# Reordering of the late part of each pipeline trip on the PE, ACT and DVE queues (attention epilogue, mixer output, feed-forward evacuation, query/key normalisation)

A Trainium2 kernel in raw Bass, reviewed for correctness before it was run.

## The reference

~~~python
import numpy as np
import jax
import jax.numpy as jnp
def _softmax(x, axis=-1):
    return jax.nn.softmax(x, axis=axis)
def _gelu(x):
    return jax.nn.gelu(x, approximate=True)
def _silu(x):
    return jax.nn.silu(x)
def _sigmoid(x):
    return jax.nn.sigmoid(x)
def _layernorm(x, axis=-1, eps=1e-05):
    m = jnp.mean(x, axis=axis, keepdims=True)
    v = jnp.var(x, axis=axis, keepdims=True)
    return (x - m) / jnp.sqrt(v + eps)
def _scatter_add(tgt, idx, src, axis=0):
    return tgt.at[idx].add(src)
def _segment_sum(src, seg, n):
    return jax.ops.segment_sum(src, seg, n)
kernel_name = 'mk_decoder_postln_d1_seqx_r8_268561'
def setup_inputs(seed: int=0):
    np.random.seed(seed)
    _w = jnp.asarray
    def _rec_inputs():
        import jax
        import jax.numpy as jnp
        _rk = jax.random.key(seed)
        x = 0.000341 + 1 * jax.random.normal(jax.random.fold_in(_rk, 1), (16, 128, 256), jnp.float32)
        _lenS = 128 - jax.random.randint(jax.random.fold_in(_rk, 7), (16,), 0, max(1, 128 // 4) + 1, jnp.int32)
        _lenS2 = 128 - jax.random.randint(jax.random.fold_in(_rk, 8), (16,), 0, max(1, 128 // 4) + 1, jnp.int32)
        _ctx_2048P = jax.random.normal(jax.random.fold_in(_rk, 11), (16, 16, 256), jnp.float32)
        _ctx_2048c = jax.random.dirichlet(jax.random.fold_in(_rk, 511), 0.3 * jnp.ones((16,), jnp.float32), (16, 128))
        _ctx_2048t = jnp.einsum('bsk,bkd->bsd', _ctx_2048c, _ctx_2048P)
        _ctx_2048t = _ctx_2048t * jax.lax.rsqrt(jnp.mean(jnp.square(_ctx_2048t)) + 1e-12) * 0.953939
        ctx_2048 = -1.47943e-05 + 1.00017 * (_ctx_2048t + 0.3 * jax.random.normal(jax.random.fold_in(_rk, 611), (16, 128, 256), jnp.float32))
        return (x, ctx_2048)
    x, ctx_2048 = _rec_inputs()
    def _L0_attn_setup():
        import jax, jax.numpy as jnp
        import numpy as np
        B, S, D = (2, 256, 256)
        H, KVH = (16, 4)
        HD = D // H
        KVD = KVH * HD
        BASE = 10000.0
        EPS = 1.1920929e-07
        def _rms_norm(t):
            return t * jax.lax.rsqrt(jnp.mean(t * t, axis=-1, keepdims=True) + EPS)
        def _rope_tables(s, dtype):
            inv_freq = 1.0 / BASE ** (jnp.arange(0, HD, 2, dtype=jnp.float32) / HD)
            t = jnp.arange(s, dtype=jnp.float32)
            freqs = jnp.outer(t, inv_freq)
            cos = jnp.cos(freqs)[None, None].astype(dtype)
            sin = jnp.sin(freqs)[None, None].astype(dtype)
            return (cos, sin)
        def _apply_rope(t, cos, sin):
            half = t.shape[-1] // 2
            t1, t2 = (t[..., :half], t[..., half:])
            return jnp.concatenate([t1 * cos + t2 * sin, -t1 * sin + t2 * cos], axis=-1)
        key = jax.random.key(seed)
        ks = jax.random.split(key, 9)
        sd = 1.0 / np.sqrt(D)
        x = jax.random.normal(ks[0], (B, S, D), jnp.float32)
        Wq = jax.random.normal(ks[1], (D, D), jnp.float32) * sd
        bq = jnp.zeros((D,), jnp.float32)
        Wk = jax.random.normal(ks[2], (KVD, D), jnp.float32) * sd
        bk = jnp.zeros((KVD,), jnp.float32)
        Wv = jax.random.normal(ks[3], (KVD, D), jnp.float32) * sd
        bv = jnp.zeros((KVD,), jnp.float32)
        Wo = jax.random.normal(ks[4], (D, D), jnp.float32) * sd
        bo = jnp.zeros((D,), jnp.float32)
        q_gain = jnp.ones((H,), jnp.float32)
        return {'x': x, 'Wq': Wq, 'bq': bq, 'Wk': Wk, 'bk': bk, 'Wv': Wv, 'bv': bv, 'Wo': Wo, 'bo': bo, 'q_gain': q_gain}
    _L0_attn_all = _L0_attn_setup()
    _L0_attn_in = {k: v for k, v in _L0_attn_all.items() if k in ('Wq', 'bq', 'Wk', 'bk', 'Wv', 'bv', 'Wo', 'bo', 'q_gain')}
    del _L0_attn_all
    def _L0_xattn_setup():
        import jax, jax.numpy as jnp
        import numpy as np
        def _wkv(time_decay, time_first, k, v):
            w = -jnp.exp(time_decay)
            u = time_first
            B, T, C = k.shape
            aa = jnp.zeros((B, C), dtype=k.dtype)
            bb = jnp.zeros((B, C), dtype=k.dtype)
            pp = jnp.full((B, C), -1e+38, dtype=k.dtype)
            def step(carry, kv_t):
                aa, bb, pp = carry
                kt, vt = kv_t
                ww = u + kt
                q = jnp.maximum(pp, ww)
                e1 = jnp.exp(pp - q)
                e2 = jnp.exp(ww - q)
                y_t = (e1 * aa + e2 * vt) / (e1 * bb + e2)
                ww2 = pp + w
                q2 = jnp.maximum(ww2, kt)
                e1b = jnp.exp(ww2 - q2)
                e2b = jnp.exp(kt - q2)
                new_carry = (e1b * aa + e2b * vt, e1b * bb + e2b, q2)
                return (new_carry, y_t)
            ks = jnp.transpose(k, (1, 0, 2))
            vs = jnp.transpose(v, (1, 0, 2))
            _, ys = jax.lax.scan(step, (aa, bb, pp), (ks, vs))
            return jnp.transpose(ys, (1, 0, 2))
        key = jax.random.key(seed)
        k1, k2, k3, k4 = jax.random.split(key, 4)
        B, T, C = (8, 128, 256)
        return {'batch_size': B, 'seq_len': T, 'embedding_dim': C, 'time_decay': jax.random.normal(k1, (C,), dtype=jnp.float32), 'time_first': jax.random.normal(k2, (C,), dtype=jnp.float32), 'k': jax.random.normal(k3, (B, T, C), dtype=jnp.float32), 'v': jax.random.normal(k4, (B, T, C), dtype=jnp.float32)}
    _L0_xattn_all = _L0_xattn_setup()
    _L0_xattn_in = {k: v for k, v in _L0_xattn_all.items() if k in ('time_decay', 'time_first')}
    del _L0_xattn_all
    def _L0_ffn_setup():
        import jax, jax.numpy as jnp
        import numpy as np
        @jax.custom_vjp
        def ste_sign(x):
            return jnp.sign(x)
        def _ste_fwd(x):
            return (jnp.sign(x), None)
        def _ste_bwd(_, g):
            return (g,)
        ste_sign.defvjp(_ste_fwd, _ste_bwd)
        D_MODEL = 256
        D_HIDDEN = 1024
        key = jax.random.key(seed)
        k_x, k_up, k_dn = jax.random.split(key, 3)
        x = jax.random.normal(k_x, (2, 256, D_MODEL), dtype=jnp.float32)
        up_weight = jax.random.normal(k_up, (D_HIDDEN, D_MODEL), dtype=jnp.float32) * 0.02
        down_weight = jax.random.normal(k_dn, (D_MODEL, D_HIDDEN), dtype=jnp.float32) * 0.02
        up_scale = jnp.ones((D_HIDDEN,), dtype=jnp.float32)
        down_scale = jnp.ones((D_MODEL,), dtype=jnp.float32)
        output_scale = jnp.ones((1,), dtype=jnp.float32)
        return {'x': x, 'up_weight': up_weight, 'down_weight': down_weight, 'up_scale': up_scale, 'down_scale': down_scale, 'output_scale': output_scale}
    _L0_ffn_all = _L0_ffn_setup()
    _L0_ffn_in = {k: v for k, v in _L0_ffn_all.items() if k in ('up_weight', 'down_weight', 'up_scale', 'down_scale', 'output_scale')}
    del _L0_ffn_all
    return {'x': x, 'ctx_2048': ctx_2048, 'L0_attn_Wq': _L0_attn_in['Wq'], 'L0_attn_bq': _L0_attn_in['bq'], 'L0_attn_Wk': _L0_attn_in['Wk'], 'L0_attn_bk': _L0_attn_in['bk'], 'L0_attn_Wv': _L0_attn_in['Wv'], 'L0_attn_bv': _L0_attn_in['bv'], 'L0_attn_Wo': _L0_attn_in['Wo'], 'L0_attn_bo': _L0_attn_in['bo'], 'L0_attn_q_gain': _L0_attn_in['q_gain'], 'L0_xattn_time_decay': _L0_xattn_in['time_decay'], 'L0_xattn_time_first': _L0_xattn_in['time_first'], 'L0_ffn_up_weight': _L0_ffn_in['up_weight'], 'L0_ffn_down_weight': _L0_ffn_in['down_weight'], 'L0_ffn_up_scale': _L0_ffn_in['up_scale'], 'L0_ffn_down_scale': _L0_ffn_in['down_scale'], 'L0_ffn_output_scale': _L0_ffn_in['output_scale']}
def reference(x, ctx_2048, L0_attn_Wq, L0_attn_bq, L0_attn_Wk, L0_attn_bk, L0_attn_Wv, L0_attn_bv, L0_attn_Wo, L0_attn_bo, L0_attn_q_gain, L0_xattn_time_decay, L0_xattn_time_first, L0_ffn_up_weight, L0_ffn_down_weight, L0_ffn_up_scale, L0_ffn_down_scale, L0_ffn_output_scale):
    import jax
    import jax.numpy as jnp
    def _L0_attn_ref(x, Wq, bq, Wk, bk, Wv, bv, Wo, bo, q_gain):
        import jax, jax.numpy as jnp
        import numpy as np
        B, S, D = (2, 256, 256)
        H, KVH = (16, 4)
        HD = D // H
        KVD = KVH * HD
        BASE = 10000.0
        EPS = 1.1920929e-07
        def _rms_norm(t):
            return t * jax.lax.rsqrt(jnp.mean(t * t, axis=-1, keepdims=True) + EPS)
        def _rope_tables(s, dtype):
            inv_freq = 1.0 / BASE ** (jnp.arange(0, HD, 2, dtype=jnp.float32) / HD)
            t = jnp.arange(s, dtype=jnp.float32)
            freqs = jnp.outer(t, inv_freq)
            cos = jnp.cos(freqs)[None, None].astype(dtype)
            sin = jnp.sin(freqs)[None, None].astype(dtype)
            return (cos, sin)
        def _apply_rope(t, cos, sin):
            half = t.shape[-1] // 2
            t1, t2 = (t[..., :half], t[..., half:])
            return jnp.concatenate([t1 * cos + t2 * sin, -t1 * sin + t2 * cos], axis=-1)
        b, s, d = x.shape
        q = (jnp.einsum('bsd,ed->bse', x, Wq) + bq).reshape(b, s, H, HD).transpose(0, 2, 1, 3)
        k = (jnp.einsum('bsd,ed->bse', x, Wk) + bk).reshape(b, s, KVH, HD).transpose(0, 2, 1, 3)
        v = (jnp.einsum('bsd,ed->bse', x, Wv) + bv).reshape(b, s, KVH, HD).transpose(0, 2, 1, 3)
        q = _rms_norm(q)
        k = _rms_norm(k)
        cos, sin = _rope_tables(s, q.dtype)
        q = _apply_rope(q, cos, sin)
        k = _apply_rope(k, cos, sin)
        q = q * q_gain[None, :, None, None]
        rep = H // KVH
        k = jnp.repeat(k, rep, axis=1)
        v = jnp.repeat(v, rep, axis=1)
        scale = HD ** (-0.5)
        attn = jnp.einsum('bhqd,bhkd->bhqk', q * scale, k)
        causal = jnp.tril(jnp.ones((s, s), dtype=bool))
        attn = jnp.where(causal[None, None], attn, -jnp.inf)
        attn = jax.nn.softmax(attn, axis=-1)
        out = jnp.einsum('bhqk,bhkd->bqhd', attn, v).reshape(b, s, d)
        return jnp.einsum('bsd,ed->bse', out, Wo) + bo
    def _L0_xattn_ref(batch_size, seq_len, embedding_dim, time_decay, time_first, k, v):
        import jax, jax.numpy as jnp
        import numpy as np
        def _wkv(time_decay, time_first, k, v):
            w = -jnp.exp(time_decay)
            u = time_first
            B, T, C = k.shape
            aa = jnp.zeros((B, C), dtype=k.dtype)
            bb = jnp.zeros((B, C), dtype=k.dtype)
            pp = jnp.full((B, C), -1e+38, dtype=k.dtype)
            def step(carry, kv_t):
                aa, bb, pp = carry
                kt, vt = kv_t
                ww = u + kt
                q = jnp.maximum(pp, ww)
                e1 = jnp.exp(pp - q)
                e2 = jnp.exp(ww - q)
                y_t = (e1 * aa + e2 * vt) / (e1 * bb + e2)
                ww2 = pp + w
                q2 = jnp.maximum(ww2, kt)
                e1b = jnp.exp(ww2 - q2)
                e2b = jnp.exp(kt - q2)
                new_carry = (e1b * aa + e2b * vt, e1b * bb + e2b, q2)
                return (new_carry, y_t)
            ks = jnp.transpose(k, (1, 0, 2))
            vs = jnp.transpose(v, (1, 0, 2))
            _, ys = jax.lax.scan(step, (aa, bb, pp), (ks, vs))
            return jnp.transpose(ys, (1, 0, 2))
        assert seq_len <= 128
        return _wkv(time_decay, time_first, k, v)
    def _L0_ffn_ref(x, up_weight, down_weight, up_scale, down_scale, output_scale):
        import jax, jax.numpy as jnp
        import numpy as np
        @jax.custom_vjp
        def ste_sign(x):
            return jnp.sign(x)
        def _ste_fwd(x):
            return (jnp.sign(x), None)
        def _ste_bwd(_, g):
            return (g,)
        ste_sign.defvjp(_ste_fwd, _ste_bwd)
        D_MODEL = 256
        D_HIDDEN = 1024
        up_w = ste_sign(up_weight)
        down_w = ste_sign(down_weight)
        hidden = jnp.einsum('bsd,hd->bsh', x, up_w) * up_scale
        hidden = jax.nn.relu(hidden)
        out = jnp.einsum('bsh,dh->bsd', hidden, down_w) * down_scale
        return out * output_scale
    x = _layernorm(x + _L0_attn_ref(x, L0_attn_Wq, L0_attn_bq, L0_attn_Wk, L0_attn_bk, L0_attn_Wv, L0_attn_bv, L0_attn_Wo, L0_attn_bo, L0_attn_q_gain), axis=-1)
    x = _layernorm(x + _L0_xattn_ref(16, 128, 256, L0_xattn_time_decay, L0_xattn_time_first, x, ctx_2048), axis=-1)
    x = _layernorm(x + _L0_ffn_ref(x, L0_ffn_up_weight, L0_ffn_down_weight, L0_ffn_up_scale, L0_ffn_down_scale, L0_ffn_output_scale), axis=-1)
    return x
_drawn_inputs = setup_inputs
def setup_inputs(seed=0):
    import zlib
    import numpy as np
    out = dict(_drawn_inputs(seed))
    spreads = {'L0_attn_bq': (0.0, 0.471),
     'L0_attn_bk': (0.0, 0.634),
     'L0_attn_bv': (0.0, 0.1),
     'L0_attn_bo': (0.0, 0.1),
     'L0_attn_q_gain': (1.0, 0.2),
     'L0_ffn_up_scale': (1.0, 0.2),
     'L0_ffn_down_scale': (1.0, 0.2)}
    factors = {}
    for name, (base, spread) in spreads.items():
        noise = np.random.default_rng([zlib.crc32(name.encode()), seed]).standard_normal(out[name].shape)
        drawn = base * np.exp(spread * noise) if base else spread * noise
        out[name] = jnp.asarray(drawn.astype(out[name].dtype))
    for name, factor in factors.items():
        out[name] = (out[name] * factor).astype(out[name].dtype)
    return out
~~~

## The kernel before

This version passed the check below.

Parts that the change does not touch are left out, as marked.

~~~python
from contextlib import ExitStack
import numpy as np
import concourse.bass as bass
from concourse import mybir
ALU = mybir.AluOpType
ACT = mybir.ActivationFunctionType
F32 = mybir.dt.float32
F16 = mybir.dt.float16
BF16 = mybir.dt.bfloat16
I32 = mybir.dt.int32
AX_X = mybir.AxisListType.X
B, S, D = 16, 128, 256
H, KVH = 16, 4
HD = D // H
KVD = KVH * HD
NQK = H + KVH
DFF = 1024
T = 2
PAIRS = B // T
NC = D // 128
NJ = DFF // 128
E = D + 2 * KVD
REP = H // KVH
VW = 32
MASKED = -1e30
BLOCKS = NQK // 2
QBLOCKS = H // 2
RMS_EPS = 1.1920929e-07
LN_EPS = 1e-5
LN_MAX = float(D) ** 0.5
GAIN_LIMIT = 16.0
DEPTH = 4
PEELED = DEPTH + 1
# ... lines 34 to 37 left out
def build(nc, x, xT, ctxT, wqkv, bqkv, gains, wo, bo, decay_in, first_in, up, down, up_s, down_s, out_s,
          rope_cos, rope_sin, ident_in, out):
    with ExitStack() as ctx:
        def sb(name, shape, dt=F32):
            return ctx.enter_context(nc.sbuf_tensor(name, shape, dt))
        def sem(name):
            return ctx.enter_context(nc.semaphore(name))
        bank = [ctx.enter_context(nc.psum_tensor(f"bank{n}", [128, 512], F32)) for n in range(8)]
# ... lines 46 to 87 left out
        v_sb = sb("v_sb", [128, T, KVH, VW])
        sq = sb("sq", [128, T * NQK, HD])
        ssum = sb("ssum", [128, T * NQK])
        msq = sb("msq", [128, T * NQK])
        lnms = sb("lnms", [128, T * NQK])
        y0 = sb("y0", [128, T * NQK])
        ysq = sb("ysq", [128, T * NQK])
        vy = sb("vy", [128, T * NQK])
        ny0 = sb("ny0", [128, T * NQK])
        rscale = sb("rscale", [128, T * NQK])
        rope_a = sb("rope_a", [128, T * NQK, HD])
        rope_b = sb("rope_b", [128, T * NQK, HD])
        rot = sb("rot", [128, T * NQK, HD])
        qn = sb("qn", [128, T * NQK, HD])
        stack = sb("stack", [128, T, NQK, 4, HD], F16)
        qT_sb = sb("qT_sb", [128, T, QBLOCKS, 128], F16)
        kT_sb = sb("kT_sb", [128, T, 2, 128], F16)
# ... lines 105 to 110 left out
        att_un = sb("att_un", [128, T, REP, S])
        att = sb("att", [128, T, H, HD])
        attT_sb = sb("attT_sb", [128, NC, T, 128])
        r1 = sb("r1", [128, T, D])
        x1 = sb("x1", [128, T, D])
# ... lines 116 to 139 left out
        names = dict(
            xT_in=16, x_in=16, ctx_in=16, stored=16,
            qkv_mm=2, kT_tr=1, qT_tr=2, scores_mm=8, pv_mm=8, attT_tr=1, wo_mm=1, x1T_tr=1, zT_tr=1,
            x2T_tr=1, rows_mm=8, rows_max=8, max_tr=1, shift_done=1, un_out=2, un_tr=2, up_mm=4, dn_mm=2,
            qk_out=1, v_out=1, sq_done=1, ssum_done=1, msq_done=1, rscale_done=1, rope_done=3, v_ready=1, ln_rms=1, y0_done=1, ysq_done=1, vy_done=1, ny0_done=1,
            rot_done=1, qn_done=1, hi_done=1, lo_done=1, stack_done=3, kT_out=1, q0_out=1, q1_out=1,
            probs_done=8, prec_done=2, att_done=2, attT_out=1, xb_done=1, r1_done=1, bn1=2, ag1=2, ve1=1,
            rs1=1, x1_done=2, ek_done=2, kv_done=1, now_done=2, scan_done=1, fix_done=1, ratio_done=2,
            ln_done=1, rec0_done=1, guess_done=2, ny_done=1, z_done=1, bn2=2, ag2=2, ve2=1,
# ... lines 149 to 173 left out
        PROJECT_IN = 16 * len(project_consts)
        NORM_IN = 16 * len(norm_consts)
        PARAMS = 16 * len(consts)
        MIXER_IN = 5
# ... lines 178 to 223 left out
        def _(pe):
            pe.wait_ge(project_in, PROJECT_IN)
            def heads_to_rows(p):
                done(pe, "stack_done", p)
                freed(pe, "attT_out", p)
                for t in range(T):
                    for b in range(2):
# ... lines 231 to 261 left out
            def scores(p, n, guarded):
# ... lines 263 to 277 left out
                if guarded:
                    for j in range(REP):
                        h = n * REP + j
                        mm = nc.tensor.matmul(ring[n % 2][:, j * S:(j + 1) * S],
                                              id_f[0:T * H, h:h + 1].to_broadcast([T * H, S]), shift[:],
                                              start=False, stop=(j == REP - 1))
                mm.then_inc(sems["scores_mm"], 1)
# ... lines 285 to 301 left out
            def project(p):
                done(pe, "xT_in", p)
                for t in range(T):
# ... lines 305 to 309 left out
                    mm.then_inc(sems["qkv_mm"], 1)
            def attention_to_channels(p):
                done(pe, "att_done", p)
                a = att[:].rearrange("p t h d -> p t (h d)")
                for c in range(NC):
                    for t in range(T):
                        mm = nc.tensor.transpose(bank[4][:, (2 * c + t) * 128:(2 * c + t + 1) * 128],
                                                 a[:, t, c * 128:(c + 1) * 128], id_f[:])
                mm.then_inc(sems["attT_tr"], 1)
            def project_out(p):
                done(pe, "attT_out", p)
                for t in range(T):
                    for c in range(NC):
                        mm = nc.tensor.matmul(bank[2][:, t * D:(t + 1) * D], attT_sb[:, c, t, :], wo_sb[:, c, :],
                                              start=(c == 0), stop=(c == NC - 1))
                mm.then_inc(sems["wo_mm"], 1)
            def mixed_to_tokens(p):
                done(pe, "z_done", p)
                for t in range(T):
# ... lines 329 to 362 left out
            def x2_to_channels(p, i):
# ... lines 364 to 366 left out
                elif active(i - 2):
                    done(pe, "attT_out", i - 2)
                else:
                    freed(pe, "x2lo_done", p)
# ... lines 371 to 382 left out
                            done(pe, "lo2_done", p)
                        else:
                            done(pe, "hidlo_done", p, (1, 2, 2, 3)[j // 2])
                    for m, part in enumerate((hid_hi, hid_lo)):
                        mm = nc.tensor.matmul(bank[1][:, t * D:(t + 1) * D], part[:, j, t * S:(t + 1) * S],
                                              dn_sb[:, j, :], start=(j == 0 and m == 0),
                                              stop=(j == NJ - 1 and m == 1))
                mm.then_inc(sems["dn_mm"], 1)
            guard_flag = []
            def attend(i, guarded):
                if active(i - 1):
                    scores(i - 1, 0, guarded)
                    scores(i - 1, 1, guarded)
                if active(i):
                    project(i)
                if active(i - 1):
                    for n in range(4):
                        scores(i - 1, n + 2, guarded)
                        products(i - 1, n)
                if active(i - 3):
                    ffn_up(i - 3, i, 0)
                if active(i - 1):
                    scores(i - 1, 6, guarded)
                    products(i - 1, 4)
                    attention_to_tokens(i - 1, 0)
                    scores(i - 1, 7, guarded)
                    products(i - 1, 5)
                if active(i - 3):
                    ffn_up(i - 3, i, 1)
                if active(i - 1):
                    products(i - 1, 6)
                    products(i - 1, 7)
                if active(i - 3):
                    ffn_up(i - 3, i, 2)
                if active(i - 1):
                    attention_to_tokens(i - 1, 1)
                if active(i - 3):
                    ffn_up(i - 3, i, 3)
            def step(i):
                if isinstance(i, int) and i == 1:
                    pe.wait_ge(params_in, PARAMS)
                    pe.wait_ge(consts_done, 7)
                    pe.wait_ge(setup_dve, MIXER_IN)
                    guard_flag.append(pe.value_load(guard[0:1, 0:1], min_val=0, max_val=1))
                if isinstance(i, int) and i == 3:
                    pe.wait_ge(signs_done, 1 + NJ)
                if active(i - 1):
                    heads_to_rows(i - 1)
                if active(i - 4):
                    ffn_down(i - 4, 0)
                if active(i - 3):
                    x2_to_channels(i - 3, i)
                if active(i - 4):
                    ffn_down(i - 4, 1)
                if active(i - 2):
                    x1_to_channels(i - 2)
                if isinstance(i, int) and i == 1:
                    pe.wait_ge(consts_done, 13)
                if not active(i - 1):
                    attend(i, False)
                else:
                    with pe.If(guard_flag[0]):
                        row_scores(i - 1)
                        attend(i, True)
                    with pe.Else():
                        attend(i, False)
                if active(i - 1):
                    attention_to_channels(i - 1)
                if active(i - 2):
                    mixed_to_tokens(i - 2)
                if active(i - 1):
                    project_out(i - 1)
            pipeline(pe, step)
        @block.scalar
        def _(act):
            nc.scalar.preload_act_table_set("natural_log_exp_and_others")
            def mixer_constants():
                act.wait_ge(params_in, PARAMS)
                nc.scalar.activation(tdec2[:], tdec[:], ACT.Exp).then_inc(setup_act, 1)
                act.wait_ge(setup_act, 1)
                nc.scalar.activation(tdec[:], tdec2[:], ACT.Exp, scale=-1.0).then_inc(setup_act, 1)
            def mixer_weights():
                act.wait_ge(setup_dve, MIXER_IN + 2)
                nc.scalar.activation(e_state[:], u_pos[:], ACT.Exp, scale=-1.0).then_inc(setup_act, 1)
                nc.scalar.activation(e_now[:], u_neg[:], ACT.Exp).then_inc(setup_act, 1)
            def signs():
                act.wait_ge(ffn_in, 32)
                nc.scalar.activation(up_sb[:], up_f[:], ACT.Sign).then_inc(signs_done, 1)
                nc.scalar.activation(dn_f[:], dn_f[:], ACT.Sign).then_inc(setup_act, 1)
            def to_rows(p):
                done(act, "kT_tr", p)
                freed(act, "scores_mm", p)
                nc.scalar.activation(kT_sb[:], bank[4].bitcast(F16)[:, 0:512].rearrange("p (t b s) -> p t b s", t=T, b=2),
                                     ACT.Copy).then_inc(sems["kT_out"], 1)
                done(act, "qT_tr", p)
                nc.scalar.activation(qT_sb[:, 0], bank[0].bitcast(F16)[:].rearrange("p (b s) -> p b s", b=QBLOCKS),
                                     ACT.Copy).then_inc(sems["q0_out"], 1)
            def exps(p, *ns):
                for n in ns:
                    done(act, "scores_mm", p, n + 1)
                    if n >= KVH:
                        done(act, "pv_mm", p, n - KVH + 1)
                    else:
                        freed(act, "pv_mm", p, k=n + KVH + 1)
                    nc.scalar.activation(probs[:, n % KVH].rearrange("p a b -> p (a b)"), ring[n % 2][:], ACT.Exp)\
                        .then_inc(sems["probs_done"], 1)
            def take_products(p, t):
                done(act, "pv_mm", p, KVH * (t + 1))
                freed(act, "un_tr", p, k=t + 1)
                nc.scalar.activation(att_un[:, t].rearrange("p j s -> p (j s)"), bank[4 - 2 * t][:], ACT.Copy)\
                    .then_inc(sems["un_out"], 1)
            def relu(p, n):
                if n == 0:
                    freed(act, "lo2_done", p)
# ... lines 497 to 499 left out
                for j in (2 * n, 2 * n + 1):
                    nc.scalar.activation(hid[:, j, :], bank[3 * (n % 2)][:, (j % 2) * T * S:(j % 2 + 1) * T * S],
                                         ACT.Relu, scale=ups_man[:, j:j + 1]).then_inc(sems["hid_done"], 1)
            def high_bits(p, n):
                done(act, "hid_done", p, 2 * n + 2)
                nc.scalar.activation(hid_hi[:, 2 * n:2 * n + 2], hid[:, 2 * n:2 * n + 2], ACT.Copy)\
                    .then_inc(sems["hidhi_done"], 1)
            def step(i):
# ... lines 508 to 512 left out
                if active(i - 3):
                    done(act, "x2T_tr", i - 3)
                    freed(act, "up_mm", i - 3)
                    nc.scalar.activation(x2hi[:].rearrange("p c t s -> p (c t s)"), bank[4][:], ACT.Copy)\
                        .then_inc(sems["x2hi_done"], 1)
                if active(i - 2):
# ... lines 519 to 523 left out
                            .then_inc(sems["ek_done"], 1)
                if active(i - 1):
                    exps(i - 1, 0, 1, 2)
                if active(i):
                    done(act, "qk_out", i)
                    freed(act, "ssum_done", i)
                    nc.scalar.activation(sq[:], qk[:], ACT.Square).then_inc(sems["sq_done"], 1)
                if active(i - 1):
                    exps(i - 1, 3)
                if active(i - 1):
                    exps(i - 1, 4)
                if active(i - 2):
                    done(act, "ratio_done", i - 2)
                    nc.scalar.activation(lnden[:], ratio[:, 1], ACT.Ln).then_inc(sems["ln_done"], 1)
                    done(act, "ln_done", i - 2)
                    freed(act, "guess_done", i - 2)
                    nc.scalar.activation(rec0[:], lnden[:], ACT.Exp, scale=-1.0).then_inc(sems["rec0_done"], 1)
                if active(i - 1):
                    exps(i - 1, 5)
                    take_products(i - 1, 0)
                if active(i):
                    done(act, "msq_done", i)
                    nc.scalar.activation(lnms[:], msq[:], ACT.Ln).then_inc(sems["ln_rms"], 1)
                    done(act, "ln_rms", i)
                    freed(act, "ny0_done", i)
                    nc.scalar.activation(y0[:], lnms[:], ACT.Exp, scale=-0.5).then_inc(sems["y0_done"], 1)
                if active(i - 1):
                    exps(i - 1, 6)
                if active(i - 1):
                    exps(i - 1, 7)
                if active(i - 3):
                    relu(i - 3, 0)
                if active(i - 1):
                    take_products(i - 1, 1)
                if active(i - 3):
                    relu(i - 3, 1)
                if active(i):
                    done(act, "qn_done", i)
                    nc.scalar.activation(stack[:, :, :, 0, :].rearrange("p t h d -> p (t h) d"), qn[:], ACT.Copy)\
                        .then_inc(sems["hi_done"], 1)
                if active(i - 3):
                    high_bits(i - 3, 0)
                    relu(i - 3, 2)
                if active(i - 1):
                    done(act, "attT_tr", i - 1)
                    freed(act, "wo_mm", i - 1)
                    nc.scalar.activation(attT_sb[:].rearrange("p c t s -> p (c t s)"), bank[4][:], ACT.Copy)\
                        .then_inc(sems["attT_out"], 1)
                if active(i - 3):
                    high_bits(i - 3, 1)
                    relu(i - 3, 3)
                if active(i):
                    if active(i - 1):
                        done(act, "pv_mm", i - 1)
                    else:
                        act.wait_ge(consts_done, 5)
                    done(act, "v_out", i)
                    nc.scalar.activation(v_sb[:, :, :, 0:HD], v_new[:], ACT.Copy).then_inc(sems["v_ready"], 1)
                if active(i - 3):
                    high_bits(i - 3, 2)
                    high_bits(i - 3, 3)
                if isinstance(i, int) and i == 0:
                    mixer_constants()
            pipeline(act, step)
        @block.gpsimd
        def _(pool):
            nc.gpsimd.memset(half_neg[:], -0.5).then_inc(consts_done, 1)
            nc.gpsimd.memset(ln_max[:], -LN_MAX).then_inc(consts_done, 1)
            nc.gpsimd.memset(v_sb[:], 1.0).then_inc(consts_done, 1)
            nc.gpsimd.memset(dec_sb[:], 1.0).then_inc(consts_done, 1)
            nc.gpsimd.memset(state[:], 0.0).then_inc(consts_done, 1)
            pool.wait_ge(consts_done, 5)
            def inverse_root(n, p):
                done(pool, f"ag{n + 1}", p)
                alone(pool)
                nc.gpsimd.tensor_scalar(veps[n][:], mv[n][:, :, 1], LN_EPS, 1.0, ALU.add, ALU.mult)\
                    .then_inc(sems[f"ve{n + 1}"], 1)
                done(pool, f"ve{n + 1}", p)
                nc.gpsimd.tensor_tensor(rstd[n][:], veps[n][:], half_neg[:, 0:T], ALU.pow)\
                    .then_inc(sems[f"rs{n + 1}"], 1)
            def low_bits(p, n):
                done(pool, "hidhi_done", p, n + 1)
                nc.gpsimd.tensor_tensor(hid_lo[:, 2 * n:2 * n + 2], hid[:, 2 * n:2 * n + 2],
                                        hid_hi[:, 2 * n:2 * n + 2], ALU.subtract).then_inc(sems["hidlo_done"], 1)
            def attention_constants():
                pool.wait_ge(params_in, PARAMS)
# ... lines 610 to 621 left out
            def rope_products(p):
                if first(p):
                    pool.wait_ge(norm_in, NORM_IN)
                done(pool, "qk_out", p)
                freed(pool, "qn_done", p)
                half = HD // 2
                c = cos_sb[:].unsqueeze(1).to_broadcast([128, T * NQK, HD])
                if not first(p):
                    nc.gpsimd.tensor_tensor(rope_a[:], qk[:], c, ALU.mult).then_inc(sems["rope_done"], 1)
                for to, of in ((0, half), (half, 0)):
                    s = sin_sb[:, to:to + half].unsqueeze(1).to_broadcast([128, T * NQK, half])
                    nc.gpsimd.tensor_tensor(rope_b[:, :, to:to + half], qk[:, :, of:of + half], s, ALU.mult)\
                        .then_inc(sems["rope_done"], 1)
            def step(i):
                if active(i - 2):
# ... lines 637 to 641 left out
                    done(pool, "ek_done", p)
                    nc.gpsimd.tensor_tensor(ke[:, 0], ke[:, 1], ctxT_sb[:], ALU.mult).then_inc(sems["kv_done"], 1)
                    done(pool, "kv_done", p)
                    freed(pool, "ratio_done", p)
                    for c in range(NC):
                        alone(pool)
                        nc.gpsimd.tensor_scalar(now[:, :, c].rearrange("p a t s -> p a (t s)"),
                                                ke[:, :, c].rearrange("p a t s -> p a (t s)"),
                                                e_now[:, c:c + 1], 1.0, ALU.mult, ALU.mult).then_inc(sems["now_done"], 1)
                if active(i - 4):
                    inverse_root(2, i - 4)
                if active(i):
                    rope_products(i)
                if active(i - 2):
                    done(pool, "rec0_done", i - 2)
                    freed(pool, "ny_done", i - 2)
                    nc.gpsimd.tensor_tensor(newt[:], ratio[:, 1], rec0[:], ALU.mult).then_inc(sems["guess_done"], 1)
                    nc.gpsimd.tensor_tensor(guess[:], ratio[:, 0], rec0[:], ALU.mult).then_inc(sems["guess_done"], 1)
                if active(i):
                    if not first(i):
                        done(pool, "rope_done", i)
                        nc.gpsimd.tensor_tensor(rot[:], rope_a[:], rope_b[:], ALU.add).then_inc(sems["rot_done"], 1)
                if active(i - 1):
                    done(pool, "x_in", i - 1)
                    freed(pool, "r1_done", i - 1)
                    nc.gpsimd.tensor_tensor(xb_sb[:], x_sb[:], bo_b[:].unsqueeze(1).to_broadcast([128, T, D]), ALU.add)\
                        .then_inc(sems["xb_done"], 1)
                if isinstance(i, int) and i == 0:
# ... lines 670 to 679 left out
        def _(dve):
            dve.wait_ge(project_in, PROJECT_IN)
            def gains_constants():
                nc.vector.memset(gain_b[:], -0.5).then_inc(setup_dve, 1)
                dve.wait_ge(norm_in, NORM_IN)
                dve.wait_ge(setup_dve, 1)
                nc.vector.tensor_scalar(gain_b[:, :, 0:H], gain_in[:], -0.5 * HD ** -0.5, None, ALU.mult)\
                    .then_inc(setup_dve, 1)
                nc.vector.tensor_tensor(gain_sq[:], gain_in[:, 0], gain_in[:, 0], ALU.mult).then_inc(setup_dve, 1)
                dve.wait_ge(setup_dve, 3)
                nc.vector.tensor_reduce(gain_top[:], gain_sq[:], AX_X, ALU.max).then_inc(setup_dve, 1)
# ... lines 691 to 695 left out
            def row_maxima(p):
# ... lines 697 to 701 left out
                freed(dve, "scores_mm", p)
                nc.vector.tensor_scalar(shift[:], bank[2][0:T * H, 0:S], -1.0, None, ALU.mult)\
                    .then_inc(sems["shift_done"], 1)
            def mixer_constants():
# ... lines 706 to 711 left out
                nc.vector.tensor_scalar(ups_man[:].bitcast(I32), ups_sb[:].bitcast(I32), -0x7F800001, 0x3F800000,
                                        ALU.bitwise_and, ALU.bitwise_or).then_inc(setup_dve, 1)
                nc.vector.tensor_scalar(dsc_b[:], dsc_b[:], osc_b[:, 0:1], None, ALU.mult).then_inc(setup_dve, 1)
                dve.wait_ge(setup_act, 2)
                dve.wait_ge(setup_dve, MIXER_IN + 5)
                for c in range(NC):
                    nc.vector.tensor_scalar(dec_sb[:, :, c].rearrange("p a t s -> p a (t s)"),
                                            dec_sb[:, :, c].rearrange("p a t s -> p a (t s)"),
                                            tdec[:, c:c + 1], None, ALU.mult).then_inc(setup_dve, 1)
                dve.wait_ge(setup_dve, MIXER_IN + 7)
                nc.vector.memset(dec_sb[:].rearrange("p a c t s -> p (a c t) s")[:, :, 0:1], 0.0).then_inc(setup_dve, 1)
                dve.wait_ge(setup_dve, MIXER_IN + 8)
            def attend_norm(p, t):
                done(dve, "un_tr", p, t + 1)
                o = bank[4 - 2 * t][:].rearrange("p (j g d) -> p j g d", j=REP, g=KVH)
                nc.vector.reciprocal(prec[:, t].rearrange("p (j g) -> p j g", j=REP), o[:, :, :, HD])\
                    .then_inc(sems["prec_done"], 1)
                done(dve, "prec_done", p, t + 1)
                freed(dve, "attT_tr", p)
                nc.vector.tensor_tensor(att[:, t].rearrange("p (g j) d -> p j g d", g=KVH), o[:, :, :, 0:HD],
                                        prec[:, t].rearrange("p (j g) -> p j g", j=REP).unsqueeze(3)
                                        .to_broadcast([128, REP, KVH, HD]), ALU.mult).then_inc(sems["att_done"], 1)
            def moments(n, p, rows):
                for t in range(T):
# ... lines 736 to 740 left out
            def normed(n, p, rows, to, name):
                done(dve, f"rs{n + 1}", p)
                for t in range(T):
                    nc.vector.tensor_scalar(to[:, t], rows[:, t, :], mv[n][:, t, 0:1], rstd[n][:, t:t + 1],
                                            ALU.subtract, ALU.mult).then_inc(sems[name], 1)
            W = NC * T * S
            def scan(p):
                done(dve, "kv_done", p)
                nc.vector.tensor_tensor_scan(state[:, 1:2 * W + 1], dec_sb[:].rearrange("p a c t s -> p (a c t s)"),
                                             ke[:].rearrange("p a c t s -> p (a c t s)"), 0.0, ALU.mult, ALU.add)\
                    .then_inc(sems["scan_done"], 1)
            def mix(p):
# ... lines 753 to 757 left out
                for c in range(NC):
                    nc.vector.scalar_tensor_tensor(
                        ratio[:, :, c].rearrange("p a t s -> p a (t s)"),
                        state[:, 0:2 * W].rearrange("p (a c n) -> p a c n", a=2, c=NC)[:, :, c, :],
                        e_state[:, c:c + 1], now[:, :, c].rearrange("p a t s -> p a (t s)"),
                        ALU.mult, ALU.add).then_inc(sems["ratio_done"], 1)
            def down_weights():
                dve.wait_ge(setup_act, 5)
                for j in range(NJ):
                    nc.vector.tensor_scalar(dn_sb[:, j], dn_f[:, j], ups_pow[:, j:j + 1], None, ALU.mult)\
                        .then_inc(signs_done, 1)
            def newton_rms(p):
                done(dve, "y0_done", p)
                nc.vector.tensor_tensor(ysq[:], y0[:], y0[:], ALU.mult).then_inc(sems["ysq_done"], 1)
                done(dve, "ysq_done", p)
                nc.vector.tensor_tensor(vy[:], ysq[:], msq[:], ALU.mult).then_inc(sems["vy_done"], 1)
                done(dve, "vy_done", p)
                nc.vector.scalar_tensor_tensor(ny0[:], vy[:], 3.0, y0[:], ALU.subtract, ALU.mult)\
                    .then_inc(sems["ny0_done"], 1)
                done(dve, "ny0_done", p)
                nc.vector.tensor_tensor(rscale[:], ny0[:], gain_b[:].rearrange("p t h -> p (t h)"), ALU.mult)\
                    .then_inc(sems["rscale_done"], 1)
            def low_bits(p):
                n = 2
# ... lines 782 to 784 left out
            def fill_stack(p):
                done(dve, "hi_done", p)
                nc.vector.tensor_tensor(stack[:, :, :, 1, :].rearrange("p t h d -> p (t h) d"), qn[:],
                                        stack[:, :, :, 0, :].rearrange("p t h d -> p (t h) d"), ALU.subtract)\
                    .then_inc(sems["lo_done"], 1)
# ... lines 790 to 793 left out
                for to, of in ((2, 1), (3, 0)):
                    nc.vector.tensor_copy(stack[:, :, H:NQK, to, :], stack[:, :, H:NQK, of, :])\
                        .then_inc(sems["stack_done"], 1)
            z = bank[5][:].rearrange("p (t d) -> p t d", t=T)
            def step(i):
                if active(i - 2):
                    p = i - 2
                    done(dve, "wo_mm", p)
                    done(dve, "xb_done", p)
                    nc.vector.tensor_tensor(r1[:].rearrange("p t d -> p (t d)"), bank[2][:],
# ... lines 804 to 833 left out
                if active(i - 4):
# ... lines 835 to 837 left out
                    nc.vector.tensor_tensor(o3[:], bank[1][:].rearrange("p (t d) -> p t d", t=T),
                                            dsc_b[:].unsqueeze(1).to_broadcast([128, T, D]), ALU.mult)\
                        .then_inc(sems["o3_done"], 1)
                    done(dve, "o3_done", p)
# ... lines 842 to 847 left out
                if active(i):
                    done(dve, "qkv_mm", i)
                    for t in range(T):
                        ins = nc.vector.tensor_tensor(qk[:, t * NQK:(t + 1) * NQK, :].rearrange("p h d -> p (h d)"),
                                                      bank[3 * t][:, 0:NQK * HD], bqk_b[:, 0:NQK * HD], ALU.add)
                    ins.then_inc(sems["qk_out"], 1)
                    freed(dve, "v_ready", i)
                    for t in range(T):
                        ins = nc.vector.tensor_tensor(v_new[:, t],
                                                      bank[3 * t][:, NQK * HD:E].rearrange("p (g d) -> p g d", g=KVH),
                                                      bqk_b[:, NQK * HD:E].rearrange("p (g d) -> p g d", g=KVH), ALU.add)
                    ins.then_inc(sems["v_out"], 1)
                if isinstance(i, int) and i == 0:
                    dve.wait_ge(norm_in, NORM_IN)
                    done(dve, "qk_out", i)
                    nc.vector.tensor_tensor(rope_a[:], qk[:], cos_sb[:].unsqueeze(1).to_broadcast([128, T * NQK, HD]),
                                            ALU.mult).then_inc(sems["rope_done"], 1)
                if active(i - 2):
                    mix(i - 2)
                if active(i):
                    done(dve, "sq_done", i)
                    nc.vector.tensor_reduce(ssum[:], sq[:], AX_X, ALU.add).then_inc(sems["ssum_done"], 1)
                    done(dve, "ssum_done", i)
                    nc.vector.tensor_scalar(msq[:], ssum[:], 1.0 / HD, RMS_EPS, ALU.mult, ALU.add)\
                        .then_inc(sems["msq_done"], 1)
                if isinstance(i, int) and i == 0:
                    gains_constants()
                if active(i):
                    newton_rms(i)
                if isinstance(i, int) and i == 0:
                    done(dve, "rope_done", i)
                    nc.vector.tensor_tensor(rot[:], rope_a[:], rope_b[:], ALU.add).then_inc(sems["rot_done"], 1)
                if active(i - 4):
                    freed(dve, "stored", i - 4)
                    normed(2, i - 4, r3, outb, "out_done")
                if active(i - 1):
                    attend_norm(i - 1, 0)
                if active(i):
                    done(dve, "rscale_done", i)
                    done(dve, "rot_done", i)
                    nc.vector.tensor_tensor(qn[:], rot[:], rscale[:].unsqueeze(2).to_broadcast([128, T * NQK, HD]),
                                            ALU.mult).then_inc(sems["qn_done"], 1)
                if active(i - 1):
                    attend_norm(i - 1, 1)
                if active(i - 2):
                    p = i - 2
                    done(dve, "guess_done", p)
                    nc.vector.scalar_tensor_tensor(ny[:], newt[:], 2.0, guess[:], ALU.subtract, ALU.mult)\
                        .then_inc(sems["ny_done"], 1)
                if active(i - 2):
                    p = i - 2
                    done(dve, "ny_done", p)
                    freed(dve, "zT_tr", p)
                    nc.vector.tensor_tensor(zT[:].rearrange("p c t s -> p (c t s)"), bank[5][:],
                                            ny[:].rearrange("p c t s -> p (c t s)"), ALU.subtract)\
                        .then_inc(sems["z_done"], 1)
                if active(i):
                    fill_stack(i)
                if active(i - 2):
                    done(dve, "zT_tr", i - 2)
                    moments(1, i - 2, z)
                if active(i - 3):
                    low_bits(i - 3)
            pipeline(dve, step)
def kernel(x, ctx_2048, L0_attn_Wq, L0_attn_bq, L0_attn_Wk, L0_attn_bk, L0_attn_Wv, L0_attn_bv, L0_attn_Wo,
           L0_attn_bo, L0_attn_q_gain, L0_xattn_time_decay, L0_xattn_time_first, L0_ffn_up_weight,
           L0_ffn_down_weight, L0_ffn_up_scale, L0_ffn_down_scale, L0_ffn_output_scale):
    import concourse.bacc as bacc
    from concourse.bass_utils import run_bass_kernel_spmd
    def a(v):
        return np.asarray(v)
    order = np.arange(H).reshape(2, 2, REP).transpose(0, 2, 1).reshape(H)
    wq = a(L0_attn_Wq).reshape(H, HD, D)[order].reshape(D, D)
    bq = a(L0_attn_bq).reshape(H, HD)[order].reshape(D)
    def chunked(w):
        return np.ascontiguousarray(w.reshape(-1, 128, w.shape[1]).transpose(1, 0, 2))
    def to_channels(v):
        return np.ascontiguousarray(a(v).reshape(PAIRS, T, S, NC, 128).transpose(0, 4, 3, 1, 2))
    inv_freq = (np.float32(1.0) / np.float32(10000.0) ** (np.arange(0, HD, 2, dtype=np.float32) / np.float32(HD)))
    freqs = np.outer(np.arange(S, dtype=np.float32), inv_freq.astype(np.float32)).astype(np.float32)
    cos, sin = np.cos(freqs), np.sin(freqs)
    arrays = {
        "x": np.ascontiguousarray(a(x).reshape(PAIRS, T, S, D).transpose(0, 2, 1, 3)),
        "xT": to_channels(x),
        "ctxT": to_channels(ctx_2048),
        "wqkv": chunked(np.concatenate([wq, a(L0_attn_Wk), a(L0_attn_Wv)]).T),
        "bqkv": np.concatenate([bq, a(L0_attn_bk), a(L0_attn_bv)]),
        "gains": a(L0_attn_q_gain)[order],
        "wo": chunked(a(L0_attn_Wo).T),
        "bo": a(L0_attn_bo),
        "decay_in": np.ascontiguousarray(a(L0_xattn_time_decay).reshape(NC, 128).T),
        "first_in": np.ascontiguousarray(a(L0_xattn_time_first).reshape(NC, 128).T),
        "up": chunked(a(L0_ffn_up_weight).T),
# ... lines 941 to 949 left out
    args = [nc.dram_tensor(f"{n}_dram", v.shape, F32, kind="ExternalInput").ap() for n, v in arrays.items()]
    result = nc.dram_tensor("out_dram", (PAIRS, S, T, D), F32, kind="ExternalOutput").ap()
# ... lines 952 to 956 left out
~~~

## The change

The change shortens the tail of each trip. On the tensor engine, the mixer's transpose back to tokens and the attention transpose to channels move inside `attend`, ahead of the last quarter of the feed-forward up projection. ScalarE evacuates the attention transpose before it makes the high halves of the stack. VectorE finishes the mixer's `zT` and the second attention normalisation before the query/key scaling. The arithmetic is meant to stay as it was, with only the order in each queue different.

~~~diff
--- before.py
+++ after.py
@@ -415,8 +415,12 @@
                 if active(i - 3):
                     ffn_up(i - 3, i, 2)
                 if active(i - 1):
                     attention_to_tokens(i - 1, 1)
+                if active(i - 2):
+                    mixed_to_tokens(i - 2)
+                if active(i - 1):
+                    attention_to_channels(i - 1)
                 if active(i - 3):
                     ffn_up(i - 3, i, 3)
             def step(i):
                 if isinstance(i, int) and i == 1:
@@ -447,10 +451,8 @@
                     with pe.Else():
                         attend(i, False)
                 if active(i - 1):
                     attention_to_channels(i - 1)
-                if active(i - 2):
-                    mixed_to_tokens(i - 2)
                 if active(i - 1):
                     project_out(i - 1)
             pipeline(pe, step)
         @block.scalar
@@ -556,22 +558,21 @@
                 if active(i - 1):
                     take_products(i - 1, 1)
                 if active(i - 3):
                     relu(i - 3, 1)
-                if active(i):
-                    done(act, "qn_done", i)
-                    nc.scalar.activation(stack[:, :, :, 0, :].rearrange("p t h d -> p (t h) d"), qn[:], ACT.Copy)\
-                        .then_inc(sems["hi_done"], 1)
-                if active(i - 3):
                     high_bits(i - 3, 0)
                     relu(i - 3, 2)
+                    high_bits(i - 3, 1)
                 if active(i - 1):
                     done(act, "attT_tr", i - 1)
                     freed(act, "wo_mm", i - 1)
                     nc.scalar.activation(attT_sb[:].rearrange("p c t s -> p (c t s)"), bank[4][:], ACT.Copy)\
                         .then_inc(sems["attT_out"], 1)
-                if active(i - 3):
-                    high_bits(i - 3, 1)
+                if active(i):
+                    done(act, "qn_done", i)
+                    nc.scalar.activation(stack[:, :, :, 0, :].rearrange("p t h d -> p (t h) d"), qn[:], ACT.Copy)\
+                        .then_inc(sems["hi_done"], 1)
+                if active(i - 3):
                     relu(i - 3, 3)
                 if active(i):
                     if active(i - 1):
                         done(act, "pv_mm", i - 1)
@@ -881,15 +882,8 @@
                     freed(dve, "stored", i - 4)
                     normed(2, i - 4, r3, outb, "out_done")
                 if active(i - 1):
                     attend_norm(i - 1, 0)
-                if active(i):
-                    done(dve, "rscale_done", i)
-                    done(dve, "rot_done", i)
-                    nc.vector.tensor_tensor(qn[:], rot[:], rscale[:].unsqueeze(2).to_broadcast([128, T * NQK, HD]),
-                                            ALU.mult).then_inc(sems["qn_done"], 1)
-                if active(i - 1):
-                    attend_norm(i - 1, 1)
                 if active(i - 2):
                     p = i - 2
                     done(dve, "guess_done", p)
                     nc.vector.scalar_tensor_tensor(ny[:], newt[:], 2.0, guess[:], ALU.subtract, ALU.mult)\
@@ -900,8 +894,15 @@
                     freed(dve, "zT_tr", p)
                     nc.vector.tensor_tensor(zT[:].rearrange("p c t s -> p (c t s)"), bank[5][:],
                                             ny[:].rearrange("p c t s -> p (c t s)"), ALU.subtract)\
                         .then_inc(sems["z_done"], 1)
+                if active(i - 1):
+                    attend_norm(i - 1, 1)
+                if active(i):
+                    done(dve, "rscale_done", i)
+                    done(dve, "rot_done", i)
+                    nc.vector.tensor_tensor(qn[:], rot[:], rscale[:].unsqueeze(2).to_broadcast([128, T * NQK, HD]),
+                                            ALU.mult).then_inc(sems["qn_done"], 1)
                 if active(i):
                     fill_stack(i)
                 if active(i - 2):
                     done(dve, "zT_tr", i - 2)
~~~

## The check

The check is the build for the chip, then a run in the instruction-level simulator with its race detector on. The run must end, and the outputs must be finite and agree with the reference within bounds. The ways it can end:

A. it passes
B. a data race: two accesses to the same memory (SBUF, PSUM or DRAM) that nothing orders, a PSUM bank conflict among them
C. a semaphore race: a wait that different increments can meet, or an increment or clear that is not ordered with a wait and can change what the wait sees
D. deadlock or hang: instructions wait on each other for ever, whether the build finds the cycle, the simulator stops, or the run times out
E. NaN or inf turns up in an output or on the way
F. wrong values: finite, but they differ from the reference by more than the check allows
G. a read of memory that was never written or still holds another tile's data, or an access out of bounds
H. the build refuses the kernel: no space, an operand or instruction that the hardware rules do not allow, or a check of the builder such as low-precision accumulation
I. the chip stops the program with an error

## The review, before the run

The elided `done` and `freed` are read from their use. `done(e, name, p, k)` waits for `p * names[name] + k`, with k defaulting to the full count. Called without a count or a distance, `freed` waits for everything of the previous pair.

**PE, `attT_tr` and bank 4 (least trusted).** `attend` now calls `attention_to_channels(i - 1)` after `attention_to_tokens(i - 1, 1)`. The diff removes `mixed_to_tokens(i - 2)` from `step`, but the `attention_to_channels(i - 1)` after the If/Else stays as a context line. Whenever pair i-1 is active, `step` takes either the If or the Else, and both run `attend`. The four transposes into `bank[4]` therefore run twice per pair, each run ending in `mm.then_inc(sems["attT_tr"], 1)`. The table still says `attT_tr=1`.

Trip 1 (pair 0):
- The first run raises `attT_tr` to 1. ACT's `done(act, "attT_tr", i - 1)` asks for 1, so ACT starts its copy of the whole of `bank[4]` into `attT_sb`.
- `ffn_up(i - 3, ...)` is inactive, so the next PE work is the second run. Its only wait is `done(pe, "att_done", p)`, already met.
- It writes all 512 columns of `bank[4]` with no wait on `attT_out`. The first PE wait on that copy is in `project_out`, after the second run.
- Nothing orders the PE write against the ACT read of the same bank and partitions. The rewritten values are the same, but the accesses still conflict. The PSUM page of the Trainium skill says a TensorE write and a ScalarE read in one bank and quadrant collide whatever the data.

Trip 2 (pair 1):
- `attT_tr` is already 2 and ACT asks for 2. Its wait passes before pair 1's transposes.
- ACT can then read `bank[4]` while it holds the t = 0 token rows that DVE's `attend_norm` reads, or while PE writes pair 1's transposes. Wrong `attT_sb` values would follow if the run went on.
- The semaphore stands at 2(p+1) after pair p against a target of p+1, so the lead grows each trip. `freed(dve, "attT_tr", p)` loses its meaning in the same way.

**`att` reuse.** The second run reads `att` later than planned. DVE's next write to it waits on `un_tr` of the next pair, which comes later in the in-order PE queue. This is safe.

**`mixed_to_tokens` in `attend`.** It still runs once per active pair, since `attend` is called on every path. It waits on `z_done`. DVE reads `bank[5]` for `zT` before that increment, and `moments(1, ...)` follows `zT_tr`. Safe.

**Deadlock.** PE needs `z_done` and `att_done` before `ffn_up` quarter 3. DVE produces both before it waits on `hi_done`. The `guess_done` that z needs comes from Pool after ACT's `rec0`, which ACT issues earlier in the trip. ACT needs quarters 0 to 2 before `attT_out` and quarter 3 only for `relu(i - 3, 3)`. ACT's `qn_done` wait follows `attT_out`, and DVE issues `attend_norm(i - 1, 1)` before `qn`. No cycle found.

**Feed-forward evacuation.** The high-bits order is still 0, 1, 2, 3. `high_bits(1)` needs `hid_done` 4, which `relu(1)` supplies earlier in the queue. Counts of `hidhi_done` are unchanged.

**Stack.** `hi_done` moves later, and `fill_stack` still waits on it. `qn` still waits on `rscale_done` and `rot_done`. Safe.

**Shapes, dtypes, initialisation.** No operand changed, so nothing new for the build to refuse. The calls of `attend` in the guarded and unguarded branches give equal increments.

The race detector should meet the bank 4 conflict in trip 1, before any output comparison. All surplus increments come from one in-order engine, so a semaphore-race report is less likely than a memory report.

Chances: A 2%, B 82%, C 5%, D 3%, E 1%, F 5%, G 1%, H 1%, I 0%.

Forecast: B.

## The result

The version failed with a data race.

~~~text
PsumBankConflict: PSUM bank conflict (core 0): Activation READ(bank4) and the earlier PE WRITE(bank4) both use PSUM bank 4, partitions 0-31, and nothing orders them: the earlier instruction is PE instruction #68 and engine Activation is only synchronized with PE instructions through #64. Two engines may not access one 2048-byte PSUM bank within the same 32-partition quadrant at the same time, reads included and whether or not their bytes overlap (here partitions 0-127 on PE and 0-127 on Activation): the bank is one single-ported RAM per partition and the hardware does not arbitrate. On trn2 the NEFF runs to completion and NRT reports TRAINIUM_NC_ERROR_TYPE_PSUM_COLLISION (NRT_EXEC_COMPLETED_WITH_ERR, code 1004), a colliding read can return corrupted data and a colliding Activation or DVE write is mostly dropped; measured for every pairing of a PE write, an Activation read or write and a DVE read or write in one block, clean across quadrants and across banks. Order the two with a semaphore wait, or put them on different banks. (neuron-cc's scheduler fences such pairs, in a pass concourse does not run; Tile serializes the accesses to each PSUM bank.)
Prior Instruction I-448 :  PE Matmult out=[dt.float32@bank4_set+384:[[512, 128], [1, 128]]] in=[dt.float32@id_f_set:[[128, 128], [1, 128]], dt.float32@att_set+384:[[512, 128], [1, 128]]] start_tensor_calc=True stop_tensor_calc=True is_transpose=True tile_size=(128, 128) tile_position=(0, 0)  update:S[attT_tr]++1
Current Instruction I-2686 : ACT Activation wait:S[attT_tr]>=1 out=[dt.float32@attT_sb_set:[[512, 128], [1, 512]]] in=[dt.float32@bank4_set:[[512, 128], [1, 512]], 0, 1, 0] func=ActivationFunctionType.Copy  update:S[attT_out]++1
~~~

## The repair

A later version passed the same check. Against the failing version:

~~~diff
--- before.py
+++ after.py
@@ -445,20 +445,18 @@
                 if not active(i - 1):
                     attend(i, False)
                 else:
                     with pe.If(guard_flag[0]):
                         row_scores(i - 1)
                         attend(i, True)
                     with pe.Else():
                         attend(i, False)
                 if active(i - 1):
-                    attention_to_channels(i - 1)
-                if active(i - 1):
                     project_out(i - 1)
             pipeline(pe, step)
         @block.scalar
         def _(act):
             nc.scalar.preload_act_table_set("natural_log_exp_and_others")
             def mixer_constants():
                 act.wait_ge(params_in, PARAMS)
                 nc.scalar.activation(tdec2[:], tdec[:], ACT.Exp).then_inc(setup_act, 1)
                 act.wait_ge(setup_act, 1)
~~~

## Why

**The fault.** The change adds `attention_to_channels(i - 1)` inside `attend`, but the old call in `step`, after the If/Else, stays as a context line:

```
                if active(i - 1):
                    attention_to_channels(i - 1)
```

When pair i-1 is active, both branches of `pe.If(guard_flag[0])` call `attend`. Whichever branch is taken, the transposes run twice per pair. The names table still has `attT_tr=1`.

**How the message comes about.** One run issues NC × T = 4 transposes and then one increment of `attT_tr`. The ACT instruction in the message has `wait:S[attT_tr]>=1`. With one planned increment per pair, that is the target for pair 0, which the PE serves in trip 1.

The first run's last transpose already takes the semaphore to 1. Everything PE does after that instruction is unordered with the copy, unless some other wait covers it.

The second run is such work. Its only wait is `done(pe, "att_done", p)`, which the first run has already passed. PE's wait for the copy, `done(pe, "attT_out", p)`, stands in `project_out`, after the second run.

The numbers fit. ACT is "only synchronized with PE instructions through #64" and the conflicting write is #68, four instructions later, which is one more run of transposes. The prior instruction writes `bank4_set+384` from `att_set+384`. That is the last transpose of a run: c = 1, t = 1 gives output column (2·1 + 1)·128 = 384, and `att` offset 256 + 128 = 384. It carries `update:S[attT_tr]++1`, the surplus increment.

The detector met the PE write first and the ACT read afterwards. Either order is possible, because nothing fixes it.

In later trips the count is wrong as well. After pair p the semaphore stands at 2(p + 1) instead of p + 1. For pair 1 ACT's wait for 2 is met before pair 1's transposes start. No run shown reaches that point.

**The repair.** It deletes the call in `step` after the If/Else and one of the two `if active(i - 1):` lines beside it, so that `project_out(i - 1)` keeps its guard. The call in `attend` remains as the only one. Each pair then has one run, one increment and one wait target, and PE's next use of bank 4 lies behind waits that were there before.

This is a cure and does not merely quiet the check. The second writer is gone, and the increments agree with the table again. The repaired version passed the same check.

**Lines with no part in it.** The moved `mixed_to_tokens`, the new ACT order of `high_bits`, `relu`, the `attT_sb` copy and the stack copy, and the DVE move of `attend_norm(i - 1, 1)` and `qn` all stay in the passing version.

**Not settled.** The definitions of `done`, `freed` and `pipeline` are left out above, so the pair-0 reading rests on how they are used. Which If branch ran is not shown. Whether the outputs of the failing version would have been wrong is not shown either.

## On a chip

It can do harm on a chip: the tool message and the PSUM page of the Trainium skill both say that a TensorE write and a ScalarE access in one bank and quadrant are not arbitrated, so an overlap in time raises a collision error and the read can return wrong data. From the second pair on, the surplus increments would also let ACT copy `bank[4]` before its transposes are written; that part rests on the count in the code and was not run.

## The review in hindsight

The review was right in letter and in place. The deciding step was to read the context lines of the diff as well as the changed ones: "the `attention_to_channels(i - 1)` after the If/Else stays as a context line". From there it counted increments against `attT_tr=1` and looked for a PE wait on `attT_out` before the second run. It found the first one only in `project_out`.

It predicted trip 1, bank 4 and the PE–ACT pair, and the message agrees with all three. It told the story with the copy starting before the second write, while the tool saw the write first. That difference does not matter, since the point was that nothing orders the two.

Its findings on the moved feed-forward, mixer and normalisation lines fit the repaired version, which keeps those moves and passes.

## What to carry to other kernels

When a change moves a call to an earlier place, check that the old call is gone, and read the unchanged context lines around the diff for it. Count the increments of each semaphore per trip against the number its waits assume; a duplicate producer can satisfy the consumer's later waits early and leave its own second write unordered. Rewriting the same values does not excuse a PSUM conflict, because the bank rule concerns accesses and ignores contents.
